# A change to a kernel

A Trainium2 kernel in raw Bass. Each change is traced through the code before it is run; then its result is given, and at the end why.

## The inputs

From the reference program:

~~~python
kernel_name = 'mk_adaln_ffn_d1_seqx_r2_6c5863'
_drawn_inputs = setup_inputs
def setup_inputs(seed: int=0):
    np.random.seed(seed)
    _w = jnp.asarray
    def _rec_inputs():
        import jax
        import jax.numpy as jnp
        _rk = jax.random.key(seed)
        x = -0.000125 + 0.9999 * jax.random.normal(jax.random.fold_in(_rk, 1), (8, 512, 2048), jnp.float32)
        _lenS = 512 - jax.random.randint(jax.random.fold_in(_rk, 7), (8,), 0, max(1, 512 // 4) + 1, jnp.int32)
        _lenS2 = 512 - jax.random.randint(jax.random.fold_in(_rk, 8), (8,), 0, max(1, 512 // 4) + 1, jnp.int32)
        itok_B_3_7 = jax.random.randint(jax.random.fold_in(_rk, 11), (8,), 3, 8, jnp.int32)
        return (x, itok_B_3_7)
    x, itok_B_3_7 = _rec_inputs()
    def _L0_cond_setup():
        import jax, jax.numpy as jnp
        import numpy as np
        RANK = 16
        ALPHA = 16.0
        SCALING = ALPHA / RANK
        N_ADAPTERS = 8
        IN_F = 2048
        OUT_F = 2048
        BATCH = 4
        SEQ = 1024
        key = jax.random.key(seed)
        kx, ka, kb, ki = jax.random.split(key, 4)
        x = jax.random.normal(kx, (BATCH, SEQ, IN_F), dtype=jnp.float32)
        A = jax.random.normal(ka, (N_ADAPTERS, OUT_F, RANK), dtype=jnp.float32) * 0.02
        B = jax.random.normal(kb, (N_ADAPTERS, RANK, IN_F), dtype=jnp.float32) * 0.02
        adapter_ids = jax.random.randint(ki, (BATCH,), 0, N_ADAPTERS, dtype=jnp.int32)
        return {'x': x, 'A': A, 'B': B, 'adapter_ids': adapter_ids}
    _L0_cond_all = _L0_cond_setup()
    _L0_cond_in = {k: v for k, v in _L0_cond_all.items() if k in ('A', 'B')}
    del _L0_cond_all
    def _L0_ffn_setup():
        import jax, jax.numpy as jnp
        import numpy as np
        import math
        B, S, IN, OUT = (4, 1024, 2048, 2048)
        E, R, K = (8, 64, 128)
        SCALE = 64.0 / 64.0
        MULTIPLIER = 1.0
        key = jax.random.key(seed)
        ks = jax.random.split(key, 6)
        return {'x': jax.random.normal(ks[0], (B, S, IN), jnp.float32), 'W_org': jax.random.normal(ks[1], (OUT, IN), jnp.float32) * 0.02, 'lora_down': jax.random.normal(ks[2], (E, IN, R), jnp.float32) * 0.02, 'lora_up': jax.random.normal(ks[3], (E, R, OUT), jnp.float32) * 0.02, 'lora_keys': jax.random.normal(ks[4], (E, K), jnp.float32), 'Wq': jax.random.normal(ks[5], (K, IN), jnp.float32) * 0.02}
    _L0_ffn_all = _L0_ffn_setup()
    _L0_ffn_in = {k: v for k, v in _L0_ffn_all.items() if k in ('W_org', 'lora_down', 'lora_up', 'lora_keys', 'Wq')}
    del _L0_ffn_all
    return {'x': x, 'itok_B_3_7': itok_B_3_7, 'L0_cond_A': _L0_cond_in['A'], 'L0_cond_B': _L0_cond_in['B'], 'L0_ffn_W_org': _L0_ffn_in['W_org'], 'L0_ffn_lora_down': _L0_ffn_in['lora_down'], 'L0_ffn_lora_up': _L0_ffn_in['lora_up'], 'L0_ffn_lora_keys': _L0_ffn_in['lora_keys'], 'L0_ffn_Wq': _L0_ffn_in['Wq']}
def setup_inputs(seed=0):
    import zlib
    import numpy as np
    out = dict(_drawn_inputs(seed))
    spreads = {}
    factors = {'L0_ffn_lora_down': 8.0, 'L0_ffn_lora_up': 8.0, 'L0_ffn_lora_keys': 8.0, 'L0_ffn_Wq': 8.0}
    for name, (base, spread) in spreads.items():
        noise = np.random.default_rng([zlib.crc32(name.encode()), seed]).standard_normal(out[name].shape)
        drawn = base * np.exp(spread * noise) if base else spread * noise
        out[name] = jnp.asarray(drawn.astype(out[name].dtype))
    for name, factor in factors.items():
        out[name] = (out[name] * factor).astype(out[name].dtype)
    return out
~~~

## The kernel

This version passes the check below. Lines that stand in the diff are not repeated here, as marked.

~~~python
import concourse.bass as bass
# ... lines 2 to 7 stand in the diff
AX = mybir.AxisListType
P = 128
PRODUCTS = ((0, 0), (0, 1), (1, 0), (0, 2), (2, 0), (1, 1), (1, 2), (2, 1))
def lora_ffn(nc, x, ids, a_tab, b_tab, w_cat, up, keys_t, ident, sel_x, sel_m, y):
    NB, _, _, S = x.shape
    C = x.shape[2]
    R = a_tab.shape[3]
    O = up.shape[2]
    ER = w_cat.shape[2] - O - P
    KE = ER // P
    E = keys_t.shape[1]
    K = keys_t.shape[0]
    NA = a_tab.shape[0]
    PAIRS = NB // 2
    OJ = O // S
    CW = w_cat.shape[2]
    WCH = 2
    WP = C // WCH
    WRING = 3
# ... lines 27 to 32 stand in the diff
    ctx = ExitStack()
    with ctx:
        def sb(name, shape, dt):
            return ctx.enter_context(nc.sbuf_tensor(name, shape, dt))
        def pb(name, shape, dt=F32):
            return ctx.enter_context(nc.psum_tensor(name, shape, dt))
        def sem(name):
            return ctx.enter_context(nc.semaphore(name))
        xs = sb("xs", [P, 4 * C * S], F32)
        xv = xs[:, :].rearrange("p (s c t) -> p s c t", s=4, c=C)
# ... lines 43 to 60 stand in the diff
        keys_sb = sb("keys_sb", [P, E], F32)
        ka = sb("ka", [R, NB, E], F32)
        ones = sb("ones", [R, P], F32)
        x_sum = [sb(f"x_sum{i}", [R, 1], F32) for i in range(2)]
        sum_wide = [sb(f"sum_wide{i}", [R, P], F32) for i in range(2)]
        smax = sb("smax", [P, 2], F32)
        sdif = sb("sdif", [P, 2, E], F32)
        sexp = sb("sexp", [P, 2, E], F32)
        ssum = sb("ssum", [P, 2], F32)
        srec = sb("srec", [P, 2], F32)
        coef = sdif
        a_raw = xs[:, C * S:C * S + NB * C * R].rearrange("p (b c r) -> p b c r", b=NB, c=C)
        w_ring = xs[:, 2 * C * S:2 * C * S + WRING * WCH * CW].rearrange(
            "p (n c m) -> p n c m", n=WRING, c=WCH)
        bx_ps = [pb(f"bx_ps{i}", [P, S]) for i in range(2)]
        m_ps = pb("m_ps", [P, S])
        sel_ps = [pb(f"sel_ps{i}", [P, S]) for i in range(2)]
        y_ps = [pb(f"y_ps{i}", [P, S]) for i in range(3)]
        NY = len(y_ps)
        p_ps = [y_ps[0], y_ps[1], y_ps[2], sel_ps[0]]
# ... lines 81 to 92 stand in the diff
        wat_copied = sem("wat_copied")
        pw_act = sem("pw_act")
        pw_dve = sem("pw_dve")
        gt_mm = sem("gt_mm")
# ... lines 97 to 104 stand in the diff
        x2_done = [sem(f"x2_done{i}") for i in range(2)]
        x3_done = [sem(f"x3_done{i}") for i in range(2)]
        xsel_mm = [sem(f"xsel_mm{i}") for i in range(2)]
        x_slots_done = [sem(f"x_slots_done{i}") for i in range(2)]
        scores_mm = sem("scores_mm")
        max_done = sem("max_done")
        dif_done = sem("dif_done")
        exp_done = sem("exp_done")
        sum_done = sem("sum_done")
        rec_done = sem("rec_done")
        coef_done = sem("coef_done")
        g_scaled_done = sem("g_scaled_done")
        delta_mm = sem("delta_mm")
        mf_done = sem("mf_done")
        m1_done = sem("m1_done")
        mr_done = sem("mr_done")
        m2_done = sem("m2_done")
        m3_done = sem("m3_done")
        msel_mm = sem("msel_mm")
        m_slots_done = sem("m_slots_done")
        y_mm = sem("y_mm")
        y_added = sem("y_added")
        block = ctx.enter_context(nc.Block())
        def slot_of(pair, i):
            return (pair % 2) * 2 + i
        def chunks(pair, i, c, n=1):
            return xs[:, bass.ds((slot_of(pair, i) * C + c) * S, n * S)]
        @block.sync
        def _(sp):
            def load_x(pair, i):
                for k in range(XP):
                    sp.dma_start(chunks(pair, i, k * XC, XC),
                                 x_rows(x, pair, i, k)).then_inc(x_in[i][k], 16)
# ... lines 138 to 144 stand in the diff
                             ).then_inc(a_in, 16)
            def load_w(n):
# ... lines 147 to 201 stand in the diff
                        nc.tensor.matmul(p_ps[j][:, :], a_ord[:, c, :], w[:, j * S:(j + 1) * S], **on)
                    nc.tensor.matmul(g_ps[:, :], a_ord[:, c, :], w[:, O:O + ER], **on)
                    last = nc.tensor.matmul(wat_ps[:, 0:NB * R], w[:, O + ER:CW], a_ord[:, c, :], **on)
                last.then_inc(w_used, 1)
# ... lines 206 to 219 stand in the diff
                mm = nc.tensor.transpose(g_ps[:, k * P:(k + 1) * P], m_rest[:, k * P:(k + 1) * P],
                                         ident_sb)
            mm.then_inc(gt_mm, 1)
            pe.wait_ge(wat_copied, 1)
            for b in range(NB):
# ... lines 225 to 231 stand in the diff
            pe.wait_ge(ka_copied, 1)
# ... lines 233 to 242 stand in the diff
                    mm = nc.tensor.matmul(m_ps[:, i * E:(i + 1) * E], sum_wide[i][:, :],
# ... lines 244 to 258 stand in the diff
                    for j in range(OJ):
                        n = i * OJ + j
                        if n < 2:
                            pe.wait_ge(x_slots_done[n], pair + 1)
                        else:
                            pe.wait_ge(m_slots_done, pair * 2 * OJ + n - 1)
                        for k in range(3):
                            rows = slice(2 * R * j, 2 * R * (j + 1))
                            mm = nc.tensor.matmul(sel_ps[n % 2][:, :], selm_sb[rows, k, i, :],
                                                  m_part[k][rows, :], start=(k == 0), stop=(k == 2))
                        mm.then_inc(msel_mm, 1)
            def update(pair, n):
                i, c = n // C, n % C
                if c % 4 == 0:
                    pe.wait_ge(m_slots_done, pair * 2 * OJ + i * OJ + c // 4 + 1)
                if n >= NY:
# ... lines 275 to 318 stand in the diff
            def exponentials(pair):
# ... lines 320 to 371 stand in the diff
                nc.vector.reduce_max(smax[:, :], s, AX.X).then_inc(max_done, 1)
                dve.wait_ge(max_done, pair + 1)
                nc.vector.tensor_tensor(sdif[:, :, :], s, smax[:, :].unsqueeze(2).broadcast_to([P, 2, E]),
                                        ALU.subtract).then_inc(dif_done, 1)
                dve.wait_ge(exp_done, pair + 1)
                nc.vector.reduce_sum(ssum[:, :], sexp[:, :, :], AX.X).then_inc(sum_done, 1)
                dve.wait_ge(sum_done, pair + 1)
                nc.vector.reciprocal(srec[:, :], ssum[:, :]).then_inc(rec_done, 1)
                dve.wait_ge(rec_done, pair + 1)
                nc.vector.tensor_tensor(coef[:, :, :], sexp[:, :, :], srec[:, :].unsqueeze(2).broadcast_to([P, 2, E]),
                                        ALU.mult).then_inc(coef_done, 1)
                dve.wait_ge(coef_done, pair + 1)
                ce = coef[:, :, :].rearrange("p i (k h) -> p k i h", h=2)
                for h in range(2):
                    rows = slice(h * P // 2, (h + 1) * P // 2)
                    g_in = gt[rows, :, bass.ds(pair * (2 * R), 2 * R)].rearrange("p k (i r) -> p k i r", i=2)
# ... lines 388 to 441 stand in the diff
    import concourse.bacc as bacc
    from concourse.bass_utils import run_bass_kernel_spmd
    x = np.asarray(inputs["x"])
    ids = np.asarray(inputs["itok_B_3_7"])
    A = np.asarray(inputs["L0_cond_A"])
    B = np.asarray(inputs["L0_cond_B"])
    W = np.asarray(inputs["L0_ffn_W_org"])
    down = np.asarray(inputs["L0_ffn_lora_down"])
    up = np.asarray(inputs["L0_ffn_lora_up"])
    keys = np.asarray(inputs["L0_ffn_lora_keys"])
    Wq = np.asarray(inputs["L0_ffn_Wq"])
    NB, S, D = x.shape
    NA, R = A.shape[0], A.shape[2]
    C = D // P
    E, _, RE = down.shape
# ... lines 457 to 467 stand in the diff
        "x": x.reshape(NB, S, C, P).transpose(0, 3, 2, 1),
        "ids": ids.reshape(1, NB),
        "a_tab": A.reshape(NA, C, P, R).transpose(0, 2, 1, 3),
        "b_tab": B.reshape(NA, R, C, P).transpose(0, 3, 2, 1),
        "w_cat": np.concatenate([by_chunk(W.T), by_chunk(down.transpose(1, 0, 2).reshape(D, E * RE)),
                                 by_chunk(Wq.T)], axis=2),
        "up": up.reshape(E * RE // P, P, D).transpose(1, 0, 2),
        "keys_t": keys.T,
        "ident": np.eye(P, dtype=np.float32),
        "sel_x": sel_x,
        "sel_m": sel_m,
    }
    nc = bacc.Bacc("TRN2", target_bir_lowering=False, num_devices=1)
    args = {}
    for name in arrays:
        arrays[name] = np.ascontiguousarray(arrays[name])
        args[name] = nc.dram_tensor(f"in_{name}", arrays[name].shape,
                                    mybir.dt.from_np(arrays[name].dtype), kind="ExternalInput").ap()
    out = nc.dram_tensor("out_y", (NB, P, C, S), F32, kind="ExternalOutput").ap()
    lora_ffn(nc, *args.values(), out)
    r = run_bass_kernel_spmd(nc, [{f"in_{n}": a for n, a in arrays.items()}], core_ids=[0])
    y = r.results[0]["out_y"]
    return y.transpose(0, 3, 2, 1).reshape(NB, S, D)
~~~

## The check

Each version is built for the chip and then run in the instruction-level simulator with its race detector on. The run must end, and the outputs must be finite and agree with the reference within bounds. A version can fail by a data race, a semaphore race, a deadlock, NaN or inf, wrong values, a read of memory that it has not written, or a refusal by the build. The simulator fills memory that was never written with NaN and refuses most reads of bytes that still belong to an earlier tile.

## Change 1, to the kernel above

~~~diff
--- before.py
+++ after.py
@@ -2,6 +2,7 @@
 from concourse import mybir
 from contextlib import ExitStack
 F32 = mybir.dt.float32
+F32R = mybir.dt.float32r
 BF16 = mybir.dt.bfloat16
 ALU = mybir.AluOpType
 ACT = mybir.ActivationFunctionType
@@ -27,6 +28,8 @@
     XP = 4
     XC = C // XP
     LAST = PAIRS - 1
+    SPLIT = [c for c in range(C) if c % XC != 1]
+    NS = len(SPLIT)
     SCORE_SCALE = 1.0 / (S * float(K) ** 0.5)
     NPROD = len(PRODUCTS)
     assert NPROD * R == P and 2 * R * OJ == P and E // 2 == KE
@@ -43,18 +46,21 @@
         up_sb = sb("up_sb", [P, KE, O], F32)
         pw = sb("pw", [P, PAIRS, S], F32)
         gt = sb("gt", [P, KE, NB * R], F32)
-        b_all = sb("b_all", [P, NB, C * R], F32)
-        b_cur = [sb(f"b_cur{i}", [P, C * R], F32) for i in range(2)]
+        b_raw = [sb(f"b_raw{i}", [P, C * R], F32) for i in range(2)]
+        b_split = [sb(f"b_split{i}", [P, C // 2, 2, 2, R], F32R) for i in range(2)]
+        x_high = [sb(f"x_high{n}", [P, S], F32R) for n in range(2)]
+        x_low = [sb(f"x_low{n}", [P, S], F32R) for n in range(2)]
         scratch = sb("scratch", [P, C * P], F32)
         a_ord = scratch[:, :].rearrange("p (c m) -> p c m", c=C)
         m_slots = [scratch[:, i * C * P // 2:(i + 1) * C * P // 2].bitcast(BF16) for i in range(2)]
-        x_part = [[sb(f"x_part{i}_{k}", [R, S], BF16) for k in range(3)] for i in range(2)]
-        x_rest = sb("x_rest", [R, S], F32)
+        x_part = [sb(f"x_part{i}", [3 * 32, S], BF16) for i in range(2)]
+        x_f = sb("x_f", [64, S], F32)
+        x_full, x_rest = x_f[0:R, :], x_f[32:32 + R, :]
         x_slots = [sb(f"x_slots{i}", [P, S], BF16) for i in range(2)]
         m_rest = sb("m_rest", [P, S], F32)
         m_part = [sb(f"m_part{k}", [P, S], BF16) for k in range(3)]
         g_scaled = sb("g_scaled", [P, KE, 2, R], F32)
-        selx_sb = sb("selx_sb", [R, 3, P], BF16)
+        selx_sb = sb("selx_sb", [3 * 32, P], BF16)
         selm_sb = sb("selm_sb", [P, 3, 2, P], BF16)
         ident_sb = m_part[0][:, :].bitcast(F32)[:, 0:P]
         wat_sb = m_part[1][:, :].bitcast(F32)[:, 0:NB * R]
@@ -81,12 +87,13 @@
         g_ps, wat_ps = sel_ps[1], m_ps
         const_in = sem("const_in")
         a_in = sem("a_in")
-        b_in = sem("b_in")
+        b_in = [sem(f"b_in{i}") for i in range(2)]
         up_in = sem("up_in")
         w_in = [sem(f"w_in{i}") for i in range(WRING)]
         x_in = [[sem(f"x_in{i}_{k}") for k in range(XP)] for i in range(2)]
         stored = [[sem(f"stored{i}_{k}") for k in range(XP)] for i in range(2)]
         ones_set = sem("ones_set")
+        parts_cleared = sem("parts_cleared")
         a_ordered = sem("a_ordered")
         w_used = sem("w_used")
         g_copied = sem("g_copied")
@@ -97,8 +104,14 @@
         ka_mm = sem("ka_mm")
         gt_copied = sem("gt_copied")
         ka_copied = sem("ka_copied")
+        b_high_done = [sem(f"b_high_done{i}") for i in range(2)]
         b_ready = [sem(f"b_ready{i}") for i in range(2)]
+        high_done = sem("high_done")
+        low_done = sem("low_done")
+        halves_used = sem("halves_used")
         bx_done = [sem(f"bx_done{i}") for i in range(2)]
+        xc_done = [sem(f"xc_done{i}") for i in range(2)]
+        xf_done = [sem(f"xf_done{i}") for i in range(2)]
         x1_done = [sem(f"x1_done{i}") for i in range(2)]
         wide_done = [sem(f"wide_done{i}") for i in range(2)]
         xr_done = [sem(f"xr_done{i}") for i in range(2)]
@@ -138,7 +151,8 @@
             def x_rows(t, pair, i, k):
                 return t[bass.ds(pair * 2 + i, 1), :, k * XC:(k + 1) * XC, :].rearrange(
                     "b p c t -> (b p) (c t)")
-            adapter = [sp.value_load(ids[0:1, b:b + 1], min_val=0, max_val=NA - 1) for b in range(NB)]
+            _, adapter = nc.values_load_multi_w_load_instructions(
+                ids[0:1, 0:NB], engines=[mybir.EngineType.SP], min_val=0, max_val=NA - 1)
             for b in range(NB):
                 sp.dma_start(a_raw[:, b, :, :].rearrange("p c r -> p (c r)"),
                              a_tab[bass.ds(adapter[b], 1), :, :, :].rearrange("a p c r -> (a p) (c r)")
@@ -147,55 +161,61 @@
                 sp.dma_start(w_ring[:, n % WRING, :, :].rearrange("p c m -> p (c m)"),
                              w_cat[:, n * WCH:(n + 1) * WCH, :].rearrange("p c m -> p (c m)")
                              ).then_inc(w_in[n % WRING], 16)
+            def load_b(pair, i):
+                if pair > 0:
+                    sp.wait_ge(bx_done[i], pair)
+                b = pair * 2 + i
+                sp.dma_start(b_raw[i][:, :],
+                             b_tab[bass.ds(adapter[b], 1), :, :, :].rearrange("a p c r -> (a p) (c r)")
+                             ).then_inc(b_in[i], 16)
             load_w(0)
+            load_b(0, 0)
+            load_b(0, 1)
             for dst, src in ((ident_sb, ident), (keys_sb[:, :], keys_t),
-                             (selx_sb[:, :, :], sel_x), (selm_sb[:, :, :, :], sel_m)):
+                             (selx_sb[:, :], sel_x), (selm_sb[:, :, :, :], sel_m)):
                 sp.dma_start(dst, src).then_inc(const_in, 16)
-            for b in range(NB):
-                sp.dma_start(b_all[:, b, :],
-                             b_tab[bass.ds(adapter[b], 1), :, :, :].rearrange("a p c r -> (a p) (c r)")
-                             ).then_inc(b_in, 16)
             for n in range(1, WP):
                 if n >= WRING:
                     sp.wait_ge(w_used, n - WRING + 1)
                 load_w(n)
             load_x(0, 0)
-            sp.wait_ge(a_ordered, NB)
+            sp.wait_ge(a_ordered, XP)
             load_x(0, 1)
             sp.dma_start(up_sb[:, :, :], up).then_inc(up_in, 16)
             sp.wait_ge(w_used, WP)
             for i in range(2):
+                load_b(1, i)
                 for k in range(XP):
                     sp.wait_ge(x_in[i][k], 16)
                 load_x(1, i)
-            def store(pair, i, k):
-                sp.wait_ge(y_added, pair * (2 * C) + (i * C + (k + 1) * XC))
+            def store(b, k):
+                pair, i = b // 2, b % 2
+                sp.wait_ge(y_added, b * C + (k + 1) * XC)
                 sp.dma_start(x_rows(y, pair, i, k), chunks(pair, i, k * XC, XC)).then_inc(stored[i][k], 16)
-            def reload(pair, i, k):
-                sp.wait_ge(stored[i][k], pair * 16 + 16)
-                sp.wait_ge(x_in[i][k], pair * 16 + 32)
+            def reload(b, k):
+                pair, i = b // 2, b % 2
+                if k == 0:
+                    load_b(pair, i)
+                sp.wait_ge(stored[i][k], (pair - 1) * 16)
+                sp.wait_ge(x_in[i][k], pair * 16)
                 sp.dma_start(chunks(pair, i, k * XC, XC),
-                             x_rows(x, pair + 2, i, k)).then_inc(x_in[i][k], 16)
-            for g in range(PAIRS):
+                             x_rows(x, pair, i, k)).then_inc(x_in[i][k], 16)
+            for b in range(NB):
                 for k in range(XP):
-                    store(g, 0, k)
-                for k in range(XP):
-                    store(g, 1, k)
-                    if g < PAIRS - 2:
-                        reload(g, 0, k)
-                if g < PAIRS - 2:
-                    for k in range(XP):
-                        reload(g, 1, k)
+                    if 4 <= b + 3 < NB:
+                        reload(b + 3, k)
+                    store(b, k)
             for i in range(2):
                 for k in range(XP):
                     sp.wait_ge(stored[i][k], 16 * PAIRS)
         @block.tensor
         def _(pe):
-            pe.wait_ge(a_ordered, NB)
             for n in range(WP):
                 pe.wait_ge(w_in[n % WRING], 16 * (n // WRING + 1))
                 for cc in range(WCH):
                     c = n * WCH + cc
+                    if c % XC == 0:
+                        pe.wait_ge(a_ordered, c // XC + 1)
                     w = w_ring[:, n % WRING, cc, :]
                     on = dict(start=(c == 0), stop=(c == C - 1))
                     for j in range(OJ):
@@ -206,14 +226,25 @@
             def bx(pair, i, first, end):
                 if first == 0:
                     pe.wait_ge(b_ready[i], pair + 1)
-                for c in range(first, end):
-                    if c % XC == 0:
+                for c in range(first * XC, end * XC):
+                    if c in SPLIT:
+                        n = SPLIT.index(c)
+                        pe.wait_ge(low_done, (pair * 2 + i) * NS + n + 1)
+                        b2 = b_split[i][:, :, :, :, :].rearrange("p q h c r -> p (q h c r)")
+                        at = (c // 2 * 4 + c % 2) * R
+                        for half in (x_high, x_low):
+                            mm = nc.tensor.matmul(bx_ps[i][0:48, :], b2[:, at:at + 48], half[n % 2][:, :],
+                                                  start=(c == 0 and half is x_high),
+                                                  stop=(c == C - 1 and half is x_low))
+                        if c < C - 1:
+                            mm.then_inc(halves_used, 1)
+                    else:
                         pe.wait_ge(x_in[i][c // XC], pair * 16 + 16)
-                    mm = nc.tensor.matmul(bx_ps[i][0:R, :], b_cur[i][:, c * R:(c + 1) * R],
-                                          chunks(pair, i, c), start=(c == 0), stop=(c == C - 1))
-                if end == C:
+                        mm = nc.tensor.matmul(bx_ps[i][0:R, :], b_raw[i][:, c * R:(c + 1) * R],
+                                              chunks(pair, i, c), start=False, stop=False)
+                if end == XP:
                     mm.then_inc(bx_done[i], 1)
-            bx(0, 0, 0, C)
+            bx(0, 0, 0, XP)
             pe.wait_ge(const_in, 16 * 4)
             pe.wait_ge(g_copied, 1)
             for k in range(KE):
@@ -225,7 +256,7 @@
                 mm = nc.tensor.matmul(wat_ps[0:R, b * E:(b + 1) * E], wat_sb[:, b * R:(b + 1) * R],
                                       keys_sb[:, :], start=True, stop=True)
             mm.then_inc(ka_mm, 1)
-            bx(0, 1, 0, C)
+            bx(0, 1, 0, XP)
             pe.wait_ge(pw_act, 2 * PAIRS)
             pe.wait_ge(pw_dve, 2 * PAIRS)
             pe.wait_ge(gt_copied, 1)
@@ -233,10 +264,8 @@
             pe.wait_ge(up_in, 16)
             def select_x(pair, i):
                 pe.wait_ge(x3_done[i], pair + 1)
-                for k in range(3):
-                    mm = nc.tensor.matmul(sel_ps[i][:, :], selx_sb[:, k, :], x_part[i][k][:, :],
-                                          start=(k == 0), stop=(k == 2))
-                mm.then_inc(xsel_mm[i], 1)
+                nc.tensor.matmul(sel_ps[i][:, :], selx_sb[:, :], x_part[i][:, :],
+                                 start=True, stop=True).then_inc(xsel_mm[i], 1)
             def scores(pair):
                 for i in range(2):
                     pe.wait_ge(wide_done[i], pair + 1)
@@ -244,15 +273,17 @@
                                           ka[:, bass.ds(pair * 2 + i, 1), :].rearrange("r b e -> r (b e)"),
                                           start=True, stop=True)
                 mm.then_inc(scores_mm, 1)
-            def delta(pair):
-                pe.wait_ge(g_scaled_done, pair * 2 + 2)
-                for k in range(KE):
+            def delta(pair, first, end):
+                if first == 0:
+                    pe.wait_ge(g_scaled_done, pair * 2 + 2)
+                for k in range(first, end):
                     for j in range(OJ):
                         mm = nc.tensor.matmul(m_ps[2 * R * j:2 * R * (j + 1), :],
                                               g_scaled[:, k, :, :].rearrange("p i r -> p (i r)"),
                                               up_sb[:, k, j * S:(j + 1) * S],
                                               start=(k == 0), stop=(k == KE - 1))
-                mm.then_inc(delta_mm, 1)
+                if end == KE:
+                    mm.then_inc(delta_mm, 1)
             def select_m(pair):
                 pe.wait_ge(m3_done, pair + 1)
                 for i in range(2):
@@ -275,44 +306,63 @@
                     pe.wait_ge(y_added, pair * 2 * C + n - NY + 1)
                 nc.tensor.matmul(y_ps[n % NY][:, :], m_slots[i][:, c * P:(c + 1) * P],
                                  x_slots[i][:, :], start=True, stop=True).then_inc(y_mm, 1)
-            def head(pair):
-                select_x(pair, 0)
-                scores(pair)
-                select_x(pair, 1)
-            with pe.Fori(0, LAST) as g:
-                head(g)
-                bx(g + 1, 0, 0, C)
-                delta(g)
-                bx(g + 1, 1, 0, 5)
-                select_m(g)
-                done = 5
-                for n in range(2 * C):
-                    update(g, n)
-                    if n % 3 == 2 and done < C:
-                        bx(g + 1, 1, done, done + 1)
-                        done += 1
-                bx(g + 1, 1, done, C)
-            head(LAST)
-            delta(LAST)
-            select_m(LAST)
-            for n in range(2 * C):
-                update(LAST, n)
+            def batch_updates(pair, i, between):
+                for k in range(C // 4):
+                    for n in range(4):
+                        update(pair, i * C + k * 4 + n)
+                    between(k)
+            def next_bx(pair):
+                return lambda k: bx(pair, 1, k - 1, k) if k else None
+            def step(pair, more):
+                batch_updates(pair, 0, next_bx(pair + 1))
+                bx(pair + 1, 1, XP - 1, XP)
+                select_x(pair + 1, 0)
+                scores(pair + 1)
+                batch_updates(pair, 1, lambda k: delta(pair + 1, k - 1, k) if k else None)
+                delta(pair + 1, KE - 1, KE)
+                select_x(pair + 1, 1)
+                if more:
+                    bx(pair + 2, 0, 0, XP)
+                select_m(pair + 1)
+            scores(0)
+            bx(1, 0, 0, XP)
+            select_x(0, 0)
+            delta(0, 0, KE)
+            select_x(0, 1)
+            select_m(0)
+            with pe.Fori(0, PAIRS - 2) as g:
+                step(g, True)
+            step(PAIRS - 2, False)
+            for i in range(2):
+                batch_updates(LAST, i, lambda k: None)
         @block.scalar
         def _(act):
-            act.wait_ge(w_used, WP)
-            for j in range(OJ // 2):
-                for g in range(PAIRS):
-                    nc.scalar.copy(pw[2 * R * j:2 * R * (j + 1), g, :],
-                                   p_ps[j][2 * R * g:2 * R * (g + 1), :]).then_inc(pw_act, 1)
-            act.wait_ge(ones_set, 1)
+            def high_half(pair, i, n):
+                c = SPLIT[n]
+                if n == 0 or c // XC != SPLIT[n - 1] // XC:
+                    act.wait_ge(x_in[i][c // XC], pair * 16 + 16)
+                before = (pair * 2 + i) * (NS - 1)
+                if n >= 2:
+                    act.wait_ge(halves_used, before + n - 1)
+                elif i == 1:
+                    act.wait_ge(bx_done[0], pair + 1) if n == 1 else act.wait_ge(halves_used, before)
+                elif not (isinstance(pair, int) and pair == 0):
+                    act.wait_ge(bx_done[1], pair + 0) if n == 1 else act.wait_ge(halves_used, before)
+                nc.scalar.copy(x_high[n % 2][:, :], chunks(pair, i, c)).then_inc(high_done, 1)
             def x_parts(pair, i):
                 act.wait_ge(bx_done[i], pair + 1)
-                nc.scalar.activation(x_part[i][0][:, :], bx_ps[i][0:R, :], ACT.Copy,
+                if i == 1:
+                    act.wait_ge(x3_done[0], pair + 1)
+                elif not (isinstance(pair, int) and pair == 0):
+                    act.wait_ge(x3_done[1], pair + 0)
+                nc.scalar.copy(x_full, bx_ps[i][0:R, :]).then_inc(xc_done[i], 1)
+                act.wait_ge(xf_done[i], pair + 1)
+                nc.scalar.activation(x_part[i][0:R, :], x_full, ACT.Copy,
                                      accum_out=x_sum[i][:, :]).then_inc(x1_done[i], 1)
                 act.wait_ge(x1_done[i], pair + 1)
                 nc.scalar.mul(sum_wide[i][:, :], ones[:, :], x_sum[i][:, :]).then_inc(wide_done[i], 1)
                 act.wait_ge(xr_done[i], pair + 1)
-                nc.scalar.copy(x_part[i][1][:, :], x_rest[:, :]).then_inc(x2_done[i], 1)
+                nc.scalar.copy(x_part[i][32:32 + R, :], x_rest).then_inc(x2_done[i], 1)
             def x_to_slots(pair, i):
                 act.wait_ge(xsel_mm[i], pair + 1)
                 nc.scalar.copy(x_slots[i][:, :], sel_ps[i][:, :]).then_inc(x_slots_done[i], 1)
@@ -320,52 +370,89 @@
                 act.wait_ge(dif_done, pair + 1)
                 nc.scalar.activation(sexp[:, :, :], sdif[:, :, :], ACT.Exp,
                                      scale=SCORE_SCALE).then_inc(exp_done, 1)
-            def m_parts(pair):
-                act.wait_ge(mf_done, pair + 1)
-                nc.scalar.copy(m_part[0][:, :], m_rest[:, :]).then_inc(m1_done, 1)
-                act.wait_ge(mr_done, pair + 1)
-                nc.scalar.copy(m_part[1][:, :], m_rest[:, :]).then_inc(m2_done, 1)
             def m_to_slots(pair):
                 for n in range(2 * OJ):
                     act.wait_ge(msel_mm, pair * 2 * OJ + n + 1)
                     nc.scalar.copy(m_slots[n // OJ][:, (n % OJ) * S:(n % OJ + 1) * S],
                                    sel_ps[n % 2][:, :]).then_inc(m_slots_done, 1)
+            def all_high(pair, i):
+                for n in range(NS):
+                    high_half(pair, i, n)
+            def m_parts(pair, beside):
+                beside(0)
+                beside(1)
+                act.wait_ge(mf_done, pair + 1)
+                nc.scalar.copy(m_part[0][:, :], m_rest[:, :]).then_inc(m1_done, 1)
+                beside(2)
+                act.wait_ge(mr_done, pair + 1)
+                nc.scalar.copy(m_part[1][:, :], m_rest[:, :]).then_inc(m2_done, 1)
+                for n in range(3, NS):
+                    beside(n)
+            def step(pair, more):
+                all_high(pair + 1, 1)
+                x_parts(pair + 1, 1)
+                x_to_slots(pair + 1, 0)
+                exponentials(pair + 1)
+                x_to_slots(pair + 1, 1)
+                m_parts(pair + 1, (lambda n: high_half(pair + 2, 0, n)) if more else (lambda n: None))
+                if more:
+                    x_parts(pair + 2, 0)
+                m_to_slots(pair + 1)
+            all_high(0, 0)
+            act.wait_ge(ones_set, 1)
+            act.wait_ge(parts_cleared, 2)
             x_parts(0, 0)
+            for j in range(OJ // 2):
+                for g in range(PAIRS):
+                    nc.scalar.copy(pw[2 * R * j:2 * R * (j + 1), g, :],
+                                   p_ps[j][2 * R * g:2 * R * (g + 1), :]).then_inc(pw_act, 1)
+            all_high(0, 1)
             x_parts(0, 1)
-            with act.Fori(0, LAST) as g:
-                x_to_slots(g, 0)
-                x_to_slots(g, 1)
-                exponentials(g)
-                x_parts(g + 1, 0)
-                m_parts(g)
-                m_to_slots(g)
-                x_parts(g + 1, 1)
-            x_to_slots(LAST, 0)
-            x_to_slots(LAST, 1)
-            exponentials(LAST)
-            m_parts(LAST)
-            m_to_slots(LAST)
+            all_high(1, 0)
+            x_to_slots(0, 0)
+            exponentials(0)
+            x_parts(1, 0)
+            m_parts(0, lambda n: None)
+            x_to_slots(0, 1)
+            m_to_slots(0)
+            with act.Fori(0, PAIRS - 2) as g:
+                step(g, True)
+            step(PAIRS - 2, False)
         @block.vector
         def _(dve):
             nc.vector.memset(ones[:, :], 1.0).then_inc(ones_set, 1)
             dve.wait_ge(a_in, 16 * NB)
-            for b in range(NB):
-                nc.vector.tensor_copy(a_ord[:, :, b * R:(b + 1) * R], a_raw[:, b, :, :]).then_inc(a_ordered, 1)
-            dve.wait_ge(w_used, WP)
-            nc.vector.tensor_copy(m_rest[:, :], g_ps[:, :]).then_inc(g_copied, 1)
-            nc.vector.tensor_copy(wat_sb, wat_ps[:, 0:NB * R]).then_inc(wat_copied, 1)
-            for j in range(OJ // 2, OJ):
-                for g in range(PAIRS):
-                    nc.vector.tensor_copy(pw[2 * R * j:2 * R * (j + 1), g, :],
-                                          p_ps[j][2 * R * g:2 * R * (g + 1), :]).then_inc(pw_dve, 1)
+            for k in range(XP):
+                cs = slice(k * XC, (k + 1) * XC)
+                nc.vector.tensor_copy(a_ord[:, cs, :].rearrange("p c (b r) -> p c b r", b=NB),
+                                      a_raw[:, :, cs, :].rearrange("p b c r -> p c b r")).then_inc(a_ordered, 1)
+            def b_halves(pair, i):
+                dve.wait_ge(b_in[i], pair * 16 + 16)
+                raw = b_raw[i][:, :].rearrange("p (q c r) -> p q c r", c=2, r=R)
+                high, low = b_split[i][:, :, 0, :, :], b_split[i][:, :, 1, :, :]
+                nc.vector.tensor_copy(high, raw).then_inc(b_high_done[i], 1)
+                dve.wait_ge(b_high_done[i], pair + 1)
+                nc.vector.tensor_tensor(low, raw, high.bitcast(F32), ALU.subtract).then_inc(b_ready[i], 1)
+            def low_half(pair, i, n):
+                count = (pair * 2 + i) * NS + n + 1
+                dve.wait_ge(high_done, count)
+                nc.vector.tensor_tensor(x_low[n % 2][:, :], chunks(pair, i, SPLIT[n]),
+                                        x_high[n % 2][:, :].bitcast(F32), ALU.subtract).then_inc(low_done, 1)
+            def low_piece(pair, i, k):
+                for n in range(NS):
+                    if SPLIT[n] // XC == k:
+                        low_half(pair, i, n)
+            def all_low(pair, i):
+                for n in range(NS):
+                    low_half(pair, i, n)
             def x_rests(pair, i):
+                dve.wait_ge(xc_done[i], pair + 1)
+                nc.vector.tensor_tensor(x_full, bx_ps[i][32:32 + R, :], x_full, ALU.add).then_inc(xf_done[i], 1)
                 dve.wait_ge(x1_done[i], pair + 1)
-                nc.vector.tensor_tensor(x_rest[:, :], bx_ps[i][0:R, :], x_part[i][0][:, :],
-                                        ALU.subtract).then_inc(xr_done[i], 1)
+                nc.vector.tensor_tensor(x_rest, x_full, x_part[i][0:R, :], ALU.subtract).then_inc(xr_done[i], 1)
                 dve.wait_ge(x2_done[i], pair + 1)
-                nc.vector.tensor_tensor(x_part[i][2][:, :], x_rest[:, :], x_part[i][1][:, :],
+                nc.vector.tensor_tensor(x_part[i][64:64 + R, :], x_rest, x_part[i][32:32 + R, :],
                                         ALU.subtract).then_inc(x3_done[i], 1)
-                dve.wait_ge(x3_done[i], pair + 1)
             def coefficients(pair):
                 dve.wait_ge(scores_mm, pair + 1)
                 s = m_ps[:, 0:2 * E].rearrange("p (i e) -> p i e", i=2)
@@ -388,54 +475,84 @@
                     nc.vector.tensor_tensor(g_scaled[rows, :, :, :], g_in,
                                             ce[rows, :, :, h].unsqueeze(3).broadcast_to([P // 2, KE, 2, R]),
                                             ALU.mult).then_inc(g_scaled_done, 1)
-            def m_rests(pair):
+            def m_rests(pair, beside):
+                beside(0)
+                beside(1)
                 dve.wait_ge(delta_mm, pair + 1)
                 nc.vector.tensor_tensor(m_rest[:, :], m_ps[:, :],
                                         pw[:, bass.ds(pair, 1), :].rearrange("p g t -> p (g t)"),
                                         ALU.add).then_inc(mf_done, 1)
+                beside(2)
                 dve.wait_ge(m1_done, pair + 1)
                 nc.vector.tensor_tensor(m_rest[:, :], m_rest[:, :], m_part[0][:, :],
                                         ALU.subtract).then_inc(mr_done, 1)
+                beside(3)
                 dve.wait_ge(m2_done, pair + 1)
                 nc.vector.tensor_tensor(m_part[2][:, :], m_rest[:, :], m_part[1][:, :],
                                         ALU.subtract).then_inc(m3_done, 1)
-            def add_updates(pair):
-                for n in range(2 * C):
-                    dve.wait_ge(y_mm, pair * 2 * C + n + 1)
-                    xc = chunks(pair, n // C, n % C)
-                    nc.vector.tensor_tensor(xc, y_ps[n % NY][:, :], xc, ALU.add).then_inc(y_added, 1)
+            def add_update(pair, n):
+                dve.wait_ge(y_mm, pair * 2 * C + n + 1)
+                xc = chunks(pair, n // C, n % C)
+                nc.vector.tensor_tensor(xc, y_ps[n % NY][:, :], xc, ALU.add).then_inc(y_added, 1)
+            def add_updates(pair, i, between):
+                for k in range(C // 4):
+                    for n in range(4):
+                        add_update(pair, i * C + k * 4 + n)
+                    between(k)
+            b_halves(0, 0)
+            b_halves(0, 1)
+            dve.wait_ge(w_used, WP)
+            nc.vector.tensor_copy(m_rest[:, :], g_ps[:, :]).then_inc(g_copied, 1)
+            nc.vector.tensor_copy(wat_sb, wat_ps[:, 0:NB * R]).then_inc(wat_copied, 1)
+            all_low(0, 0)
+            dve.wait_ge(parts_cleared, 2)
+            x_rests(0, 0)
+            for j in range(OJ // 2, OJ):
+                for g in range(PAIRS):
+                    nc.vector.tensor_copy(pw[2 * R * j:2 * R * (j + 1), g, :],
+                                          p_ps[j][2 * R * g:2 * R * (g + 1), :]).then_inc(pw_dve, 1)
             dve.wait_ge(gt_mm, 1)
             nc.vector.tensor_copy(gt[:, :, :].rearrange("p k m -> p (k m)"), g_ps[:, :]).then_inc(gt_copied, 1)
             dve.wait_ge(ka_mm, 1)
             nc.vector.tensor_copy(ka[:, :, :].rearrange("r b e -> r (b e)"),
                                   wat_ps[0:R, 0:NB * E]).then_inc(ka_copied, 1)
-            x_rests(0, 0)
+            all_low(0, 1)
             x_rests(0, 1)
+            b_halves(1, 0)
+            for n in range(4):
+                low_half(1, 0, n)
             dve.wait_ge(gt_copied, 1)
             dve.wait_ge(pw_act, 2 * PAIRS)
             dve.wait_ge(pw_dve, 2 * PAIRS)
-            with dve.Fori(0, LAST) as g:
-                coefficients(g)
-                x_rests(g + 1, 0)
-                m_rests(g)
-                add_updates(g)
-                x_rests(g + 1, 1)
-            coefficients(LAST)
-            m_rests(LAST)
-            add_updates(LAST)
+            coefficients(0)
+            for n in range(4, NS):
+                low_half(1, 0, n)
+            x_rests(1, 0)
+            b_halves(1, 1)
+            m_rests(0, lambda n: None)
+            def step(pair, more):
+                add_updates(pair, 0, lambda k: low_piece(pair + 1, 1, k - 1) if k else None)
+                low_piece(pair + 1, 1, XP - 1)
+                x_rests(pair + 1, 1)
+                if more:
+                    b_halves(pair + 2, 0)
+                coefficients(pair + 1)
+                add_updates(pair, 1, lambda k: None)
+                m_rests(pair + 1, (lambda n: low_half(pair + 2, 0, n)) if more else (lambda n: None))
+                if more:
+                    for n in range(4, NS):
+                        low_half(pair + 2, 0, n)
+                    x_rests(pair + 2, 0)
+                    b_halves(pair + 2, 1)
+            with dve.Fori(0, PAIRS - 2) as g:
+                step(g, True)
+            step(PAIRS - 2, False)
+            for i in range(2):
+                add_updates(LAST, i, lambda k: None)
         @block.gpsimd
         def _(pool):
-            def b_to_place(pair, i):
-                nc.gpsimd.tensor_copy(b_cur[i][:, :],
-                                      b_all[:, bass.ds(pair * 2 + i, 1), :].rearrange("p b m -> p (b m)")
-                                      ).then_inc(b_ready[i], 1)
-            pool.wait_ge(b_in, 16 * NB)
             for i in range(2):
-                b_to_place(0, i)
-            with pool.Fori(1, PAIRS) as g:
-                for i in range(2):
-                    pool.wait_ge(bx_done[i], g + 0)
-                    b_to_place(g, i)
+                nc.gpsimd.memset(x_part[i][:, :], 0.0).then_inc(parts_cleared, 1)
 def kernel(**inputs):
     import numpy as np
     import ml_dtypes
@@ -457,11 +574,11 @@
     K = Wq.shape[0]
     def by_chunk(t):
         return t.reshape(C, P, -1).transpose(1, 0, 2)
-    sel_x = np.zeros((R, 3, P), ml_dtypes.bfloat16)
+    sel_x = np.zeros((3 * 32, P), ml_dtypes.bfloat16)
     sel_m = np.zeros((P, 3, 2, P), ml_dtypes.bfloat16)
     for s, (mp, xp) in enumerate(PRODUCTS):
         for r in range(R):
-            sel_x[r, xp, s * R + r] = 1
+            sel_x[xp * 32 + r, s * R + r] = 1
             for i in range(2):
                 sel_m[i * R + r::2 * R, mp, i, s * R + r] = 1
     arrays = {
~~~

### Trace

1. The diff, hunk by hunk.
 - Adds `F32R`, `SPLIT` (chunks with `c % XC != 1`) and `NS`. With D=2048, C=16, XC=4, so SPLIT omits 1, 5, 9, 13 and NS=12. PAIRS=4, LAST=3, OJ=4, R=16, E=8, KE=4.
 - SBUF: `b_all`/`b_cur` give way to `b_raw`, `b_split`, `x_high`, `x_low`; `x_part` becomes [96,S] with parts at rows 0, 32, 64; `x_f` is added; `selx_sb` becomes [96,P].
 - Semaphores: `b_in` becomes a pair; `parts_cleared`, `b_high_done`, `high_done`, `low_done`, `halves_used`, `xc_done`, `xf_done` are added.
 - sync: new register loads, `load_b`, new store/reload order.
 - tensor: `a_ordered` per piece, split `bx`, one-matmul `select_x`, staged `delta`, a pipelined `step`.
 - scalar and vector: half production and new pipelines. gpsimd: two memsets.
 - host: `sel_x` is [96,P].

2. Space. Removed: `b_all` 8·256·4 = 8192 bytes, `b_cur` 2048, small parts. Added: `b_raw` 2048, `b_split` 2·16·2·16... Each is C/2·2·2·R = 8·64 = 512 elements, 2048 bytes, two make 4096. `x_high`/`x_low` are four times S·4 = 8192. `x_part` changes from 6 KiB to 2 KiB, `x_f` 2048 replaces `x_rest`. The sum shrinks or stays level.

3. Split layout. `b_split` is (q, h, c, r): flat offset q·64 + h·32 + c·16 + r. `at = (c//2*4 + c%2)*16`: c=0 gives 0, columns 0..47 are high c0, high c1, low c0. Output rows 0–15 are high, 16–31 junk, 32–47 low. c=3: at=(4+1)·16=80, columns 80..127: high c3, low c2, low c3. Good. c=15: at=(28+1)·16=464, end 512, inside 512. `x_rests` adds `bx_ps[32:48]` to `x_full`, which is rows 0–15. Chunk 1 goes in fp32 to rows 0..15 with `start=False`.

4. Does accumulation keep its bits? c=0, half x_high has `start=True` on rows 0..47: quadrants 0 and 1, whole bank cleared and set. Chunk 1 then adds to rows 0..15. Final `stop` is at c=15, x_low (15 % 4 = 3, in SPLIT). The Trainium skill's PSUM page says `first_mm` clears bank × written quadrants; both quadrants are covered by the first matmul. `bx_ps` of one index has one open group. Fine.

5. Is fp32r legal for its producers? `x_high` is written by a ScalarE copy with F32R output, `x_low` by VectorE, both `b_split` halves by VectorE. Each matmul pairs F32R with F32R. Moving size 512, stationary 48 columns. The subtraction reads `high.bitcast(F32)`, and stores low rounded to F32R. Products high·high, low·high, high·low, low·low cover full precision.

6. Is `halves_used` consistent? It rises once per split chunk with c < 15, so NS−1 = 11 per bx, and n=11 is counted by `bx_done`. For n≥2, slot n%2 was last read by n−2, count before + n−1: before=11b, and n−2's increment is number n−1. Matches. For n=0 in the next batch the slot was read last by n=10 of the previous: count 11·b = `before`. For n=1 the last reader was n=11: `bx_done` of the previous batch. i=1 waits `bx_done[0]` ≥ pair+1; i=0 waits `bx_done[1]` ≥ pair. Matches. `low_half` waits `high_done` count, which follows that wait, so `x_low`'s reuse is ordered through ACT.

7. Low wait on chunk data: `chunks` is read by DVE after `high_done`, whose ACT wait on `x_in` covers it by order. The first chunk of each piece k is n with new c//XC, waited. PE chunk 1 waits itself.

8. Does a reload overwrite an x chunk too soon? Slots are (pair%2)*2+i. `reload(b+3,k)` in the loop starts at b=1 (b+3=4: pair 2, i 0), waits `stored[0][k] ≥ 16`, the store of batch 0. Then `store(1,k)`. The stored chunk has y added, itself after bx read. `load_b(2,0)` waits `bx_done[0] ≥ 2`, bx(1,0). That covers PE fp32 reads of `b_raw` and, transitively via `low_done`/`b_ready`, DVE reads. `b_raw` read by DVE in `b_halves` precedes `b_ready`, which PE waits. `b_in[i]` has one in-flight load: pair·16+16. Fine.

9. `load_b(1,i)` waits `bx_done[i] ≥ 1`. Sync then `load_x(1,0)` overwrites xs slot 2, which is `w_ring` (starts at 2CS), after `w_used` WP. `a_raw` sits at slot 1 with size NB·C·R=2048 floats; `a_ordered ≥ XP` guards. w_ring is 3·2·CW = 6·(2048+512+128)=16128 floats, within slots 2–3. Slot 3 is `load_x(1,1)`, same wait. Sync waits `bx_done[0]≥1`: PE bx(0,0) needs ACT halves, `b_ready`, w matmuls; no dependence on later sync. `load_b(1,1)` needs `bx_done[1] ≥ 1`: bx(0,1) follows `ka_mm`, needing `const_in`, `g_copied`, `wat_copied`; all loaded earlier. bx(0,1) needs slots from ACT `all_high(0,1)`, after `x_parts(0,0)` and pw copies. All run.

10. PSUM borrowing: `p_ps` uses y_ps and `sel_ps[0]`, `g_ps = sel_ps[1]`, `wat_ps = m_ps`. New `scores(0)` after `ka_copied` writes `m_ps`. `select_x(0,0)` writes `sel_ps[0]`, after PE waits `pw_act`, `pw_dve`. `select_x(0,1)` on `sel_ps[1]`, after `gt_copied`. ACT's `pw` copies moved after `x_parts(0,0)`, with no own `w_used` wait: `bx_done[0]` ≥ 1 on PE follows all w matmuls in issue order, and MATMULs complete in order by the Trainium skill's TensorE page. DVE keeps `w_used`.

11. Prologue timing: PE order scores(0), bx(1,0), select_x(0,0), delta(0), select_x(0,1), select_m(0). ACT: all_high(1,0), x_to_slots(0,0), exponentials(0), x_parts(1,0), m_parts(0), x_to_slots(0,1), m_to_slots(0). x_to_slots(0,0) needs select_x(0,0), which in PE comes after bx(1,0), which needs `low_done` all 12 of pair 1. DVE: 4 lows, then coefficients(0), which waits `exp_done`, which comes on ACT after x_to_slots(0,0), which needs bx(1,0) complete, needing lows 4..11, issued by DVE only after coefficients(0). Is this a cycle? 

12. Follow the queues with numbers. ACT `all_high(1, 0)`: pair=1, i=0, before = 2·11 = 22. n=0 needs `halves_used` ≥ 22, n=1 needs `bx_done[1]` ≥ 1, n=2 needs 23, n=5 needs 26, n=6 needs 27. PE in `bx(1, 0, 0, XP)` raises `halves_used` past 26 only with chunk n=4, after `pe.wait_ge(low_done, ...)` for 2·12+4+1 = 29. DVE has issued `for n in range(4): low_half(1, 0, n)`, so `low_done` stands at 24+4 = 28. Its next increment is in `for n in range(4, NS)`, behind `coefficients(0)`. So PE waits at 29 with `halves_used` = 26, and ACT waits at n=6 for 27.

13. Can `coefficients(0)` finish? `scores_mm` comes from `scores(0)`, before bx on PE, so max and dif run. Then `dve.wait_ge(exp_done, pair + 1)` needs 1. The increment is `then_inc(exp_done, 1)` in `exponentials(0)`, which ACT issues after `all_high(1, 0)` and `x_to_slots(0, 0)`. ACT is held in `all_high` at n=6. The printed step 12 and 13 lines form a cycle: DVE waits for ACT, ACT for PE, PE for DVE. No other line raises `exp_done`, `low_done` or `halves_used` here. These queues issue in program order, so no schedule escapes.

14. Remaining places. In `step`, DVE calls `x_rests(pair + 1, 1)` and `coefficients(pair + 1)` with all lows of that batch already issued, and PE puts `bx(pair + 2, 0)` after `select_x(pair + 1, 1)`, so the steady state lacks this cycle. `x_part` padding rows 16–31, 48–63 and 80–95 are zeroed by the gpsimd memset, with both ACT and DVE waiting `parts_cleared` ≥ 2; `select_x` reads 96 rows, all written. `x_f` rows 16–31 are never read.

15. Does anything fail sooner? Up to the prologue `bx(1, 0)`, `b_split` use in `b_halves(1, 0)` overwrites what bx(0,0) read; DVE's `xc_done[0]` wait in `x_rests(0, 0)` follows `bx_done[0]`, so it is ordered. `x_rest` shared by i=0 and i=1 is ordered by the `x3_done[0]` wait on ACT before `x_full` is rewritten. No build rule on the F32R operands is seen to break: the inputs of the split matmuls are written as F32R. The register load helper's inner workings are not printed.

16. Weighing: the race and accumulation checks close, and the cycle of steps 12 and 13 is certain on every schedule, with constants 29, 28, 26 and 27 from printed lines. The forecast is that the run stops in the prologue, with vector on `exp_done`, scalar on `halves_used` and tensor on `low_done`.

Verdict before the run: it deadlocks (chance of passing: 4 in 100).

### Result

The version deadlocked.

~~~text
DeadlockException: Deadlock detected!
simulate(): machine quiescent with 55 timeline(s) still parked — deadlock:
  core 0 I-1490: parked on SemWait { wait: SyncWait { sync_type: semaphore, id: 142, ant_name: Some("halves_used"), wait_mode: sem_ge_imm, wait_value: Some(27), wait_reg: None }, receive_overhead_ns: 8 }
  core 0 I-2103: parked on SemWait { wait: SyncWait { sync_type: semaphore, id: 166, ant_name: Some("exp_done"), wait_mode: sem_ge_imm, wait_value: Some(1), wait_reg: None }, receive_overhead_ns: 7 }
[cut]
~~~

## Trying a fix

Steps 12 and 13 found this cycle. The message's `halves_used` 27 is scalar at n=6 of `all_high(1, 0)`, and its `exp_done` 1 is vector inside `coefficients(0)`. The cut part likely holds tensor's `low_done` 29. Lows 4 to 11 must precede `coefficients(0)`.

~~~diff
--- before.py
+++ after.py
@@ -525,7 +525,7 @@
             dve.wait_ge(pw_act, 2 * PAIRS)
             dve.wait_ge(pw_dve, 2 * PAIRS)
-            coefficients(0)
             for n in range(4, NS):
                 low_half(1, 0, n)
+            coefficients(0)
             x_rests(1, 0)
             b_halves(1, 1)
~~~

With lows 4 to 11 issued first, `low_done` reaches 36, `bx(1, 0, 0, XP)` ends, and `select_x(0, 0)` releases `exponentials(0)`. Counts and space stay unchanged. The loop's `step` has no such cycle when followed over all queues. The remaining risk is a race or wrong values in `step` that the prologue hang hid, such as the reuse of `sel_ps[0]`, ordered only through the scalar queue. A pass is likely. Chance of passing: 80 in 100.

The patched version passed the check.

The pass shows that no ring of waits is left and that the check finds no second fault behind it, though the patched version was not run on a chip. The patch cures the fault. It gives up having the maximum and difference of `coefficients(0)` ahead of lows 4 to 11. "Lows 4 to 11 must precede `coefficients(0)`" is too strong: by the printed waits, placing `exponentials(0)` on scalar after the fourth high half of `all_high(1, 0)` (n=3) and before the seventh (n=6) also breaks the ring. Ahead of the fourth it would make another ring, because vector issues lows 0 to 3 before `coefficients(0)`.

## Why change 1 failed

The deciding rule comes from the code: each engine meets its waits in program order, and here the waits form a ring. Before the change, `bx` waited only for `b_ready` and `x_in`, from gpsimd and the loads, so it could finish with vector held in `coefficients`. A chip would hang too; the Trainium skill's page on debugging hangs names unsatisfiable semaphore waits as a cause.

The trace in hindsight. The forecast of a deadlock was right, and by the real cause. Step 11 raised the question and steps 12 and 13 decided it; both hold, and their numbers recount.

The pass of the patched version, which differs only in the vector order of the prologue, bears out the split layout, the F32R operands, the reloads and the steady-state loop, which steps 2 to 10, 14 and 15 examined, as far as the simulator's check reaches.

To carry over. When a change pipelines the next batch's work into a prologue shared by several engines, write each engine's order side by side and check that no engine must finish a whole batch before giving the signal that another, partway through that batch, waits for.
